# Softmax denominators: ScalarE evacuation and a transposed reciprocal on VectorE, with the lone-row masks moved from GpSimd to VectorE

A Trainium2 kernel in raw Bass, reviewed for correctness before it was run.

## The reference

~~~python
import numpy as np
import jax
import jax.numpy as jnp
def _softmax(x, axis=-1):
    return jax.nn.softmax(x, axis=axis)
def _gelu(x):
    return jax.nn.gelu(x, approximate=True)
def _silu(x):
    return jax.nn.silu(x)
def _sigmoid(x):
    return jax.nn.sigmoid(x)
def _layernorm(x, axis=-1, eps=1e-05):
    m = jnp.mean(x, axis=axis, keepdims=True)
    v = jnp.var(x, axis=axis, keepdims=True)
    return (x - m) / jnp.sqrt(v + eps)
def _scatter_add(tgt, idx, src, axis=0):
    return tgt.at[idx].add(src)
def _segment_sum(src, seg, n):
    return jax.ops.segment_sum(src, seg, n)
kernel_name = 'mk_adj_preln_d2_adj_r2_0a3ae3'
def setup_inputs(seed: int=0):
    np.random.seed(seed)
    _w = jnp.asarray
    def _rec_inputs():
        import jax
        import jax.numpy as jnp
        _gk = jax.random.key(seed)
        x = -9.806e-05 + 1 * jax.random.normal(jax.random.fold_in(_gk, 1), (4096, 64), jnp.float32)
        _a = jax.random.bernoulli(jax.random.fold_in(_gk, 2), 0.000976562, (4096, 4096))
        _a = jnp.logical_or(_a, jnp.swapaxes(_a, -1, -2))
        _a = jnp.logical_or(_a, jnp.eye(4096, dtype=bool))
        adj = _a.astype(jnp.int32)
        return (x, adj)
    x, adj = _rec_inputs()
    def _L0_gnn_setup():
        import jax, jax.numpy as jnp
        import numpy as np
        ALPHA = 0.2
        NEG_BIG = -9000000000000000.0
        key = jax.random.key(seed)
        k1, k2, k3, k4, k5 = jax.random.split(key, 5)
        N, M, F_in, F_out = (4096, 4096, 64, 64)
        item_embs = jax.random.normal(k1, (N, F_in), dtype=jnp.float32)
        entity_embs = jax.random.normal(k2, (M, F_in), dtype=jnp.float32)
        adj = jax.random.randint(k3, (N, M), 0, 2, dtype=jnp.int32)
        W = jax.random.normal(k4, (F_in, F_out), dtype=jnp.float32)
        a = jax.random.normal(k5, (2 * F_out, 1), dtype=jnp.float32)
        return {'item_embs': item_embs, 'entity_embs': entity_embs, 'adj': adj, 'W': W, 'a': a}
    _L0_gnn_all = _L0_gnn_setup()
    _L0_gnn_in = {k: v for k, v in _L0_gnn_all.items() if k in ('entity_embs', 'W', 'a')}
    del _L0_gnn_all
    def _L1_gnn_setup():
        import jax, jax.numpy as jnp
        import numpy as np
        N = 8192
        D = 64
        key = jax.random.key(seed)
        kx, ka = jax.random.split(key)
        x = jax.random.normal(kx, (N, D), dtype=jnp.float32)
        adj = jax.random.randint(ka, (N, N), 0, 2, dtype=jnp.int32)
        return {'x': x, 'adj': adj}
    _L1_gnn_all = _L1_gnn_setup()
    _L1_gnn_in = {k: v for k, v in _L1_gnn_all.items() if k in ()}
    del _L1_gnn_all
    return {'x': x, 'adj': adj, 'L0_gnn_entity_embs': _L0_gnn_in['entity_embs'], 'L0_gnn_W': _L0_gnn_in['W'], 'L0_gnn_a': _L0_gnn_in['a']}
def reference(x, adj, L0_gnn_entity_embs, L0_gnn_W, L0_gnn_a):
    import jax
    import jax.numpy as jnp
    def _L0_gnn_ref(item_embs, entity_embs, adj, W, a):
        import jax, jax.numpy as jnp
        import numpy as np
        ALPHA = 0.2
        NEG_BIG = -9000000000000000.0
        F_out = W.shape[1]
        Wh = item_embs @ W
        We = entity_embs @ W
        a1 = a[:F_out, 0]
        a2 = a[F_out:, 0]
        scores = (Wh @ a1)[:, None] + (We @ a2)[None, :]
        e = jnp.where(scores > 0, scores, ALPHA * scores)
        e = jnp.where(adj > 0, e, NEG_BIG)
        attention = jax.nn.softmax(e, axis=1)
        entity_emb_weighted = attention @ entity_embs
        h_prime = entity_emb_weighted + item_embs
        return jax.nn.elu(h_prime)
    def _L1_gnn_ref(x, adj):
        import jax, jax.numpy as jnp
        import numpy as np
        N = 8192
        D = 64
        a = (adj == 1).astype(x.dtype)
        return jnp.matmul(a, x) + x
    h = jnp.maximum(_layernorm(x, axis=-1), 0.0)
    x = x + _L0_gnn_ref(h, L0_gnn_entity_embs, adj, L0_gnn_W, L0_gnn_a)
    h = jnp.maximum(_layernorm(x, axis=-1), 0.0)
    x = x + _L1_gnn_ref(h, adj)
    return x
_drawn_inputs = setup_inputs
def setup_inputs(seed=0):
    import zlib
    import numpy as np
    out = dict(_drawn_inputs(seed))
    spreads = {}
    factors = {}
    for name, (base, spread) in spreads.items():
        noise = np.random.default_rng([zlib.crc32(name.encode()), seed]).standard_normal(out[name].shape)
        drawn = base * np.exp(spread * noise) if base else spread * noise
        out[name] = jnp.asarray(drawn.astype(out[name].dtype))
    for name, factor in factors.items():
        out[name] = (out[name] * factor).astype(out[name].dtype)
    return out
~~~

## The kernel before

This version passed the check below.

Parts that the change does not touch are left out, as marked.

~~~python
from contextlib import ExitStack
import concourse.bass as bass
from concourse import mybir
P = 128
F32 = mybir.dt.float32
BF16 = mybir.dt.bfloat16
FP8 = mybir.dt.float8e4
I32 = mybir.dt.int32
U16 = mybir.dt.uint16
U8 = mybir.dt.uint8
ALU = mybir.AluOpType
ACT = mybir.ActivationFunctionType
X = mybir.AxisListType.X
ALPHA = 0.2
EPS = 1e-5
HALF = 512
SUB = HALF // P
HALVES = (1, 1, 2, 2, 2)
CHUNK = 2048
RING = 22
YS = 4
LANDS = 3
TWO = 36
EARLY = 11
RATE = 1.6
LEAD = RING - 1
KC = 32
STEPS = 18
SHIFT = 13
BASE = 6
ROUND = 1.5 * 2.0 ** 23
FLOOR = 16.0
ORDER = ((0, 0), (0, 1), (1, 0), (1, 1), (2, 0), (2, 1), (3, 0), (3, 1), (0, 2), (0, 3), (1, 2), (1, 3),
         (2, 2), (2, 3), (3, 2), (3, 3), (0, 4), (0, 5), (1, 4), (1, 5), (2, 4), (2, 5), (3, 4), (3, 5),
         (0, 6), (0, 7), (1, 6), (1, 7), (2, 6), (2, 7), (3, 6), (3, 7))
PIECE_AT = (78, 82, 88, 92, 98, 102, 108, 112, 118, 122, 128, 132, 136, 140, 144, 148, 152, 156)
PIECES = len(PIECE_AT)
VISITS = (1, 3, 5, 7, 9)
OPENS = (0, 2, 4, 6, 8, 10, 12, 14, 16)
SHARED = 12
def graph_layers(nc, adj_t, xt, ent, w_t, a_cols, eye, out, edges_dram, part_dram, N, M, D):
    NB = len(HALVES)
    NH = N // HALF
    NP = NH // 2
    NT = M // P
    IT = N // P
    NQ = NT // 4
    first = [sum(HALVES[:b]) for b in range(NB + 1)]
    chunk0 = [f * NQ for f in first]
    NC = chunk0[NB]
    STEPS_ALL = NB * NT
    def width(b):
        return HALVES[b] * HALF
    def tiles(b):
        return 4 // HALVES[b]
    def block_of(q):
        return max(b for b in range(NB) if chunk0[b] <= q)
    def step_of(p):
        b = block_of(p)
# ... lines 60 to 66 left out
    def before(q):
        return max([r for r in range(q) if slot(r) == slot(q)], default=None)
    def code_at(q):
        p = (q - EARLY) / RATE
# ... lines 71 to 76 left out
    def sum_at(b, k):
        n = code_at(chunk0[b] + (k + 1) * HALVES[b] - 1) + 2
        return max(n, read_at(b - 1) + 2) if b >= 2 else n
    def read_at(b):
        return sum_at(b, NQ - 1) + 1
    TURN = [read_at(b + 1) - b * NT + d for b, d in ((0, 2), (1, 2), (2, 1), (3, 1))]
    LARGEST = [t + 2 for t in TURN]
    SHIFTS = [t + 3 for t in TURN]
    VROWS = [SHIFTS[0] + 2, SHIFTS[1] + 1, SHIFTS[2] + 1, SHIFTS[3] + 1]
    SROWS = [(11,), (17, 21), (16, 18), (16, 18)]
    FIN = [dict(inv=1, bc=3, t=4, e=7, xc=10, sq=11, var=13, vs=14, h=17, hi=18, mid=21)]
    FIN += [dict(inv=0, bc=2, t=3, e=5, xc=7, sq=8, var=9, vs=10, h=12, hi=13, mid=14)] * (NB - 2)
    LONE_AT = 6
    ctx = ExitStack()
    with ctx:
        def sb(name, shape, dt):
            return ctx.enter_context(nc.sbuf_tensor(name, shape, dt))
        def ps(name, shape, dt=F32):
            return ctx.enter_context(nc.psum_tensor(name, shape, dt))
        def sem(name):
            return ctx.enter_context(nc.semaphore(name))
# ... lines 98 to 101 left out
        s8b = sb("s8b", [P, 2, 2 * HALF], F32)
        vx = sb("vx", [P, 2, 2 * HALF], BF16)
        gmax = sb("gmax", [P, 2 * HALF], F32)
        xs = sb("xs", [P, NP, HALF], F32)
        h0 = sb("h0", [P, NP, HALF], F32)
        enta = sb("enta", [P, NT, D + 1], F32)
        h3 = sb("h3", [P, IT, 3 * D], BF16)
        gtab = sb("gtab", [P, NT, KC], BF16)
        num = sb("num", [P, HALF], F32)
        ta = sb("ta", [P, HALF], F32)
        tm = sb("tm", [P, HALF], F32)
        rs = sb("rs", [P, HALF], F32)
        rows = sb("rows", [P, HALF], F32)
        mats = sb("mats", [P, 4, P], F32)
        eyeb = sb("eyeb", [P, P], BF16)
# ... lines 117 to 151 left out
        mean2 = mean.rearrange("p (s d) -> p s d", s=2)[:, :, 0]
        inv = rows[D:P]
        lone = rows[0:3].bitcast(BF16)
        prod = am[:, 16:20].rearrange("p c n -> p (c n)").bitcast(F32)[:, 0:NT * D].rearrange(
            "p (t d) -> p t d", d=D)
# ... lines 157 to 176 left out
        rowp = pa[:, 3]
        def acc(h):
            return pb[:, h % 3]
        def gather(v):
# ... lines 181 to 196 left out
        consts = sem("consts")
        zeroed = sem("zeroed")
        eyeb_ready = sem("eyeb_ready")
        dve_chain = sem("dve_chain")
# ... lines 201 to 226 left out
        srow_ps = sem("srow_ps")
        s8_ready = sem("s8_ready")
        coded = sem("coded")
        masked = sem("masked")
        g_done = sem("g_done")
        gmax_ready = sem("gmax_ready")
        gt_ps = sem("gt_ps")
        um_ready = sem("um_ready")
        vd_ready = sem("vd_ready")
        vrow_ps = sem("vrow_ps")
        vx_ready = sem("vx_ready")
        lone_ready = sem("lone_ready")
        am_ready = sem("am_ready")
        y_made = sem("y_made")
        exp_done = sem("exp_done")
        pv_done = sem("pv_done")
        num_sb = sem("num_sb")
        inv_sb = sem("inv_sb")
        inv_ps = sem("inv_ps")
        t_ready = sem("t_ready")
        neg_ready = sem("neg_ready")
        expm_ready = sem("expm_ready")
        c_ready = sem("c_ready")
        xc_ps = sem("xc_ps")
        sq_ready = sem("sq_ready")
        var_ps = sem("var_ps")
        relu_ready = sem("relu_ready")
        var_sb = sem("var_sb")
        rstd_ready = sem("rstd_ready")
        hh_ready = sem("hh_ready")
        hn_ps = sem("hn_ps")
        hi_ready = sem("hi_ready")
        rest_ready = sem("rest_ready")
        mid_ready = sem("mid_ready")
        h_ready = sem("h_ready")
# ... lines 262 to 264 left out
        def unit_of(j):
            return max(b for b in range(NB) if first[b] <= j) + 1
        def lanes(b):
            return slice(first[b] % 2 * D, first[b] % 2 * D + HALVES[b] * D)
        def pair(b):
            return first[b] // 2
        def halved(b):
            at = slice(first[b] * SUB, first[b + 1] * SUB)
            return rs[:, 0:HALVES[b] * SUB * D].rearrange("p (t d) -> p t d", d=D), at
        block = ctx.enter_context(nc.Block())
        @block.sync
        def _(sp):
# ... lines 277 to 312 left out
            for q in range(NC):
                if q == TWO + 2:
                    store(TWO - 1)
                if before(q) is not None:
                    store(before(q))
                sp.dma_start(land[:, slot(q)], adj_t[q]).then_inc(landed[slot(q)], 16)
# ... lines 319 to 332 left out
        def _(pool):
            g = nc.gpsimd
            steps = [0]
            def link(ins):
                steps[0] += 1
                ins.then_inc(pool_chain, 1)
                pool.wait_ge(pool_chain, steps[0])
            g.iota(krow[:], [[1, KC]], base=0, channel_multiplier=0,
                   allow_small_or_imprecise_dtypes=True).then_inc(consts, 1)
# ... lines 342 to 348 left out
            g.memset(mhalf[:], -0.5).then_inc(consts, 1)
            g.memset(rows[:], 0.0).then_inc(zeroed, 1)
            g.memset(num[:], 0.0).then_inc(zeroed, 1)
            pool.wait_ge(consts, 6)
            pool.wait_ge(w1_sb, 1)
            g.tensor_tensor(w8[:], onesf[:], w1c[:].to_broadcast([P, P]), ALU.mult).then_inc(w8_ready, 1)
            pool.wait_ge(ld_eye, 16)
            link(g.tensor_tensor(w8s[:], w1c[:].to_broadcast([P, 2]), mean2, ALU.mult))
            g.tensor_scalar(w8s[:], w8s[:], float(D), 0.0, ALU.mult, ALU.add).then_inc(w8_ready, 1)
            def spread_out(p):
                pool.wait_ge(var0_sb, min(p, 1) + 1)
                link(g.tensor_scalar(rstd0[:, p], rstd0[:, p], 1.0, EPS, ALU.mult, ALU.add))
                link(g.tensor_tensor(rstd0[:, p], rstd0[:, p], mhalf[:], ALU.pow))
# ... lines 362 to 364 left out
            spread_out(0)
            pool.wait_ge(ld_ent, 16)
            w = NT // 2
            link(g.tensor_tensor(epart, enta[:, 0:w], enta[:, w:2 * w], ALU.add))
            while w > 2:
                w //= 2
                link(g.tensor_tensor(epart[:, 0:w], epart[:, 0:w], epart[:, w:2 * w], ALU.add))
            g.tensor_tensor(epart[:, 0], epart[:, 0], epart[:, 1], ALU.add).then_inc(epart_ready, 1)
            for p in range(1, NP):
                spread_out(p)
            pool.wait_ge(esum_sb, 1)
            def third(k, dst):
                return g.tensor_tensor(dst, esp[:, 0], eyef[:, k:k + 1].to_broadcast([P, D + 1]), ALU.mult)
            link(g.tensor_copy(esp[:, 0], esum[:, 0]))
            link(g.tensor_tensor(esum[:, 0], esum[:, 0], esp[:, 0], ALU.subtract))
            link(third(0, esp[:, 1]))
            link(g.tensor_copy(esp[:, 0], esum[:, 0]))
            link(g.tensor_tensor(esum[:, 0], esum[:, 0], esp[:, 0], ALU.subtract))
            link(third(1, esum[:, 1]))
            link(g.tensor_tensor(esp[:, 1], esp[:, 1], esum[:, 1], ALU.add))
            link(g.tensor_copy(esp[:, 0], esum[:, 0]))
            link(third(2, esum[:, 1]))
            g.tensor_tensor(esp[:, 1], esp[:, 1], esum[:, 1], ALU.add).then_inc(esp_ready, 1)
            def lone_rows(b):
                pool.wait_ge(vx_ready, first[b + 1])
                if b >= 1:
                    pool.wait_ge(pv_done, (b - 1) * NT + LONE_AT + 2)
                g.tensor_scalar(lone[:, 0:width(b)], vx[0:3, b % 2, 0:width(b)], -2.0 ** 126 * (1 - 2.0 ** -9), None,
                                ALU.is_le).then_inc(lone_ready, 1)
            def finish(b):
                p, r = pair(b), lanes(b)
                pool.wait_ge(t_ready, b + 1)
                link(g.tensor_tensor(ta[:], ta[:], h0[:, p], ALU.add))
                g.tensor_scalar(tm[:], ta[:], 0.0, None, ALU.min).then_inc(neg_ready, 1)
                link(g.tensor_scalar(ta[:], ta[:], 0.0, None, ALU.max))
                pool.wait_ge(expm_ready, b + 1)
                link(g.tensor_tensor(ta[:], ta[:], tm[:], ALU.add))
                g.tensor_tensor(xs[r, p], ta[r], xs[r, p], ALU.add).then_inc(c_ready, 1)
                pool.wait_ge(var_sb, b + 1)
                link(g.tensor_scalar(rstd[:], rstd[:], 1.0, EPS, ALU.mult, ALU.add))
                link(g.tensor_tensor(rstd[:], rstd[:], mhalf[:], ALU.pow))
                g.tensor_scalar(rstd[:], rstd[:], 0.5, 0.0, ALU.mult, ALU.add).then_inc(rstd_ready, 1)
                hh, at = halved(b)
                pool.wait_ge(hi_ready, b + 1)
                g.tensor_tensor(hh, hh, h3[:, at, 0:D], ALU.subtract).then_inc(rest_ready, 1)
                pool.wait_ge(mid_ready, b + 1)
                g.tensor_tensor(h3[:, at, 2 * D:3 * D], hh, h3[:, at, D:2 * D], ALU.subtract).then_inc(h_ready, 1)
            pool.wait_ge(zeroed, 2)
            lone_rows(0)
            for b in range(NB):
                if b + 1 < NB:
                    lone_rows(b + 1)
                finish(b)
        @block.scalar
        def _(act):
            sc = nc.scalar
            act.wait_ge(wrow_ps, 1)
            sc.copy(wrow[:], turned[:, 0:D]).then_inc(wrow_sb, 1)
            sc.activation(w1c[:], turned[:, D:D + 1], ACT.Copy, scale=1 - ALPHA).then_inc(w1_sb, 1)
            act.wait_ge(ld_eye, 16)
            sc.copy(eyeb[:], eyef).then_inc(eyeb_ready, 1)
            sc.activation(eye2[:], eyef, ACT.Copy, scale=2.0).then_inc(eyeb_ready, 1)
            def mask(q):
                act.wait_ge(coded, q + 1)
                if q == 15:
                    act.wait_ge(wrow_ps, 1)
                if q == 16:
                    act.wait_ge(tb_ready, 1)
                    act.wait_ge(esum_ps, 1)
                if q >= RING:
                    act.wait_ge(y_made, step_past(q - RING))
                sc.activation(am[:, q % RING], code[:, slot(q)], ACT.Sign).then_inc(masked, 1)
            def s_rows(b, h):
                i = h - first[b]
                act.wait_ge(srow_ps, h + 1)
                if b >= 2 and i == 0:
                    act.wait_ge(y_made, (b - 1) * NT)
                sc.copy(s8b[:, b % 2, i * HALF:(i + 1) * HALF], bank_s(b, i)).then_inc(s8_ready, 1)
            def v_rows(b, h):
                i = h - first[b]
                act.wait_ge(vrow_ps, h + 1)
                if b >= 2 and i == 0:
                    act.wait_ge(am_ready, chunk0[b - 1])
                    act.wait_ge(lone_ready, b - 1)
                sc.copy(vx[:, b % 2, i * HALF:(i + 1) * HALF], bank_s(b, i)).then_inc(vx_ready, 1)
            def numerator(h):
                b = max(b for b in range(NB) if first[b] <= h)
                act.wait_ge(pv_done, (b + 1) * NT)
                if b >= 1:
                    act.wait_ge(t_ready, b)
                else:
                    act.wait_ge(zeroed, 2)
                s = h % 2 * D
                sc.copy(num[s:s + D], acc(h)[0:D, :]).then_inc(num_sb, 1)
            def negatives(b):
                act.wait_ge(neg_ready, b + 1)
                sc.activation(tm[:], tm[:], ACT.Exp).then_inc(expm_ready, 1)
            def squares(b):
                act.wait_ge(xc_ps, b + 1)
                sc.activation(tm[:], turned, ACT.Square).then_inc(sq_ready, 1)
                sc.activation(ta[:], turned, ACT.Relu).then_inc(relu_ready, 1)
            def variances(b):
                act.wait_ge(var_ps, b + 1)
                if b >= 1:
                    act.wait_ge(hh_ready, b)
                sc.copy(rstd[:], rowp[:, 0:2 * SUB]).then_inc(var_sb, 1)
            def highs(b):
                hh, at = halved(b)
                act.wait_ge(hh_ready, b + 1)
                sc.copy(h3[:, at, 0:D], hh).then_inc(hi_ready, 1)
            def middles(b):
                hh, at = halved(b)
                act.wait_ge(rest_ready, b + 1)
                sc.copy(h3[:, at, D:2 * D], hh).then_inc(mid_ready, 1)
            def move_out(k):
                act.wait_ge(piece_done, VISITS[k] + 1)
                if k == 0:
                    act.wait_ge(stored[2], 16 * sum(slot(q) == 2 for q in range(NC)))
                else:
                    act.wait_ge(ev_stored, 16 * k)
                sc.copy(ev, pb[:, 3]).then_inc(ev_ready, 1)
                act.wait_ge(ev_ready, k + 1)
                act.dma_start(part_dram[:, k], ev).then_inc(ev_stored, 16)
            for p in range(NP):
                act.wait_ge(x0_ps, p + 1)
                sc.activation(yp[:, p, 0:HALF], pb[:, p], ACT.Square).then_inc(x0_sq, 1)
                sc.activation(h0[:, p], pb[:, p], ACT.Relu).then_inc(x0_relu, 1)
            def variances0(k, pairs):
                act.wait_ge(var0_ps, k)
                sc.copy(rstd0[:, pairs].rearrange("p u (s c) -> p u c s", s=2),
                        rowp[:, pairs.start * 2 * SUB:pairs.stop * 2 * SUB].rearrange("p (u c s) -> p u c s", c=SUB, s=2)
                        ).then_inc(var0_sb, 1)
# ... lines 497 to 502 left out
            act.wait_ge(esum_ps, 1)
            sc.copy(esum[:, 0], turned[:, 2 * D:3 * D + 1]).then_inc(esum_sb, 1)
            mask(NQ)
            v_rows(0, 0)
# ... lines 507 to 509 left out
            for n in range(STEPS_ALL):
                b, jt = n // NT, n % NT
                act.wait_ge(y_made, n + 1)
                y = yp[:, n % YS, 0:width(b)]
                sc.activation(y, y, ACT.Exp, bias=tbias[:, jt:jt + 1]).then_inc(exp_done, 1)
                if b >= 1:
                    f = FIN[b - 1]
                    for h in range(first[b - 1], first[b]):
                        if jt == f["inv"] + h - first[b - 1]:
                            numerator(h)
                    if jt == f["e"]:
# ... lines 521 to 538 left out
                for q in range(EARLY, NC):
                    if code_at(q) + 1 == n:
                        mask(q)
            for h in range(first[NB - 1], NH):
                numerator(h)
            negatives(NB - 1)
# ... lines 545 to 553 left out
        def _(dve):
# ... lines 555 to 560 left out
            def codes(q):
                dve.wait_ge(landed[slot(q)], 16 * uses(q))
                if before(q) is not None:
                    dve.wait_ge(stored[slot(q)], 16 * (uses(q) - 1))
                    dve.wait_ge(masked, before(q) + 1)
# ... lines 566 to 576 left out
            link(v.tensor_reduce(tcol[:], prod, X, ALU.add))
            v.tensor_reduce(m2[:, 0:1], tcol[:], X, ALU.max)
            link(v.tensor_reduce(m2[:, 2:3], tcol[:], X, ALU.min))
            v.tensor_scalar(m2[:, 1:2], m2[:, 2:3], -1.0, None, ALU.mult).then_inc(m2_ready, 1)
            v.tensor_scalar(t8neg[:], tcol[:], ALPHA - 1.0, None, ALU.mult)
            codes(0)
            dve.wait_ge(m2t_ps, 1)
            link(v.tensor_reduce(r2[:], turned[0:2, 2 * P:3 * P], X, ALU.max))
            v.tensor_scalar(d2[:], eyef[0:2, 0:2], r2[:], None, ALU.mult).then_inc(d2_ready, 1)
            codes(1)
            dve.wait_ge(lim_ps, 1)
            link(v.tensor_copy(lim[:, 0:2], turned[:, 3 * P:3 * P + 2]))
            link(v.tensor_tensor(lim[:, 2:3], lim[:, 0:1], lim[:, 1:2], ALU.add))
            link(v.tensor_scalar(lim[:, 2:3], lim[:, 2:3], 1e-30, None, ALU.max))
            link(v.reciprocal(lim[:, 3:4], lim[:, 2:3]))
            link(v.tensor_scalar(lim[:, 4:5], lim[:, 3:4], KC - 1.0, None, ALU.mult))
            link(v.tensor_scalar(kq[:, 0], tcol[:], lim[:, 1:2], lim[:, 4:5], ALU.add, ALU.mult))
            link(v.tensor_scalar(kq[:, 1], kq[:, 0], ROUND, None, ALU.add))
            link(v.tensor_scalar(kq[:, 2], kq[:, 1], ROUND, None, ALU.subtract))
            link(v.tensor_tensor(kq[:, 3], kq[:, 0], kq[:, 2], ALU.subtract))
            link(v.tensor_scalar(kq[:, 1], kq[:, 3], 0.5, float(STEPS), ALU.add, ALU.mult))
            link(v.tensor_scalar(kq[:, 0], kq[:, 1], ROUND, None, ALU.add))
            link(v.tensor_scalar(kq[:, 1], kq[:, 0], ROUND, None, ALU.subtract))
            v.tensor_scalar(pw[:], kq[:, 1], SHIFT * 2.0 ** 23, BASE * 2.0 ** 23, ALU.mult, ALU.add)
            dve.wait_ge(consts, 6)
# ... lines 602 to 605 left out
            codes(2)
            link(v.tensor_scalar(lim[:, 5:6], lim[:, 2:3], 1.0 / ((KC - 1.0) * STEPS), None, ALU.mult))
            link(v.tensor_scalar(lim[:, 6:7], lim[:, 5:6], -1.5 * STEPS + 0.5 - BASE / SHIFT + 0.05, None, ALU.mult))
            link(v.tensor_tensor(lim[:, 7:8], lim[:, 6:7], lim[:, 1:2], ALU.subtract))
            link(v.tensor_scalar(lim[:, 8:9], lim[:, 7:8], -ALPHA, 0.0, ALU.mult, ALU.max))
            link(v.tensor_scalar(lim[:, 9:10], lim[:, 8:9], FLOOR, None, ALU.add))
            v.tensor_scalar(tbias[:], tcol[:], lim[:, 9:10], None, ALU.add).then_inc(tb_ready, 1)
            codes(3)
            for p in range(NP):
                normed(p)
                codes(4 + p)
            def read_sums(b):
                W = width(b)
                sums = pa[:, 0:HALVES[b]].rearrange("p k i -> p (k i)").bitcast(I32)
                dve.wait_ge(g_done, (b + 1) * NQ)
                if b >= 1:
                    dve.wait_ge(gt_ps, first[b])
                link(v.tensor_scalar(gmax[:, 0:W], sums, wk[:], None, ALU.min))
                v.scalar_tensor_tensor(out=gmax[:, 0:W], in0=sums, scalar=2.0 ** -23 / SHIFT, in1=gmax[:, 0:W],
                                       op0=ALU.mult, op1=ALU.add).then_inc(gmax_ready, 1)
            def largest(b, h):
                i = h - first[b]
                dve.wait_ge(gt_ps, h + 1)
                v.tensor_reduce(um[:, i * SUB:(i + 1) * SUB], bank_t(b, i).rearrange("p (c k) -> p c k", k=P),
                                X, ALU.max).then_inc(um_ready, 1)
            def shifts(b):
                s = HALVES[b] * SUB
                dve.wait_ge(um_ready, first[b + 1])
                dve.wait_ge(s_col, 1)
# ... lines 635 to 637 left out
                link(v.scalar_tensor_tensor(out=vq[:, 2, 0:s], in0=vq[:, 0, 0:s], scalar=ALPHA, in1=vq[:, 1, 0:s],
                                            op0=ALU.mult, op1=ALU.max))
                link(v.tensor_scalar(vb[:, 0, 0:s], vq[:, 2, 0:s], -1.0, lim[:, 9:10], ALU.mult, ALU.subtract))
                link(v.scalar_tensor_tensor(out=vb[:, 1, 0:s], in0=vq[:, 3, 0:s], scalar=-8.0, in1=vb[:, 0, 0:s],
                                            op0=ALU.add, op1=ALU.max))
                link(v.tensor_tensor(vb[:, 2, 0:s].bitcast(U16), vb[:, 1, 0:s].bitcast(U16),
                                     unit[:, 0:s].bitcast(U16), ALU.bitwise_xor))
                if b >= 1:
                    dve.wait_ge(vrow_ps, first[b])
                v.tensor_tensor(vd[:, 0:s], eyeb[:].unsqueeze(1).to_broadcast([P, s, P]),
                                vb[:, 2, 0:s].unsqueeze(2).to_broadcast([P, s, P]), ALU.mult).then_inc(vd_ready, 1)
            def put_shift(b, c):
                q = chunk0[b] + c
                if c == 0:
                    dve.wait_ge(vx_ready, first[b + 1])
                at = am[:, q % RING].bitcast(U16).rearrange("p (t i) -> p t i", t=tiles(b))
                v.tensor_tensor(at, at, vx[:, b % 2, 0:width(b)].bitcast(U16).unsqueeze(1).to_broadcast(
                    [P, tiles(b), width(b)]), ALU.bitwise_xor).then_inc(am_ready, 1)
            def inverse(h):
                b = max(b for b in range(NB) if first[b] <= h)
                dve.wait_ge(pv_done, (b + 1) * NT)
                if b >= 1:
                    dve.wait_ge(inv_ps, b)
                else:
                    dve.wait_ge(zeroed, 2)
                s = D + h % 2 * 32
                v.reciprocal(rows[s:s + 1], acc(h)[D:D + 1, :]).then_inc(inv_sb, 1)
            def weighted(b):
                dve.wait_ge(inv_ps, b + 1)
                dve.wait_ge(num_sb, first[b + 1])
                if b >= 1:
                    dve.wait_ge(hn_ps, b)
                v.tensor_tensor(ta[:], num[:], turned, ALU.mult).then_inc(t_ready, 1)
            def normed_again(b):
                m = HALVES[b]
                s = first[b] % 2
                dve.wait_ge(hn_ps, b + 1)
                dve.wait_ge(rstd_ready, b + 1)
                if b >= 1:
                    dve.wait_ge(h_ready, b)
                hh, at = halved(b)
                v.tensor_tensor(hh.rearrange("p (s c) d -> p c s d", s=m),
                                turned.rearrange("p (c s d) -> p c s d", c=SUB, d=D)[:, :, s:s + m],
                                rstd[:].rearrange("p (c s) -> p c s", s=2)[:, :, s:s + m].unsqueeze(3).to_broadcast(
                                    [P, SUB, m, D]), ALU.mult).then_inc(hh_ready, 1)
            codes(NQ)
            dve.wait_ge(s8c_ps, 1)
            v.tensor_copy(s8c[:].rearrange("p (u s c) -> p u c s", s=2, c=SUB),
                          pb[:, 3, 0:IT].rearrange("p (u c s) -> p u c s", s=2, c=SUB)).then_inc(s_col, 1)
            dve.wait_ge(eyeb_ready, 2)
            read_sums(0)
            codes(NQ + 1)
            largest(0, 0)
            shifts(0)
            codes(NQ + 2)
            put_shift(0, 0)
            for n in range(STEPS_ALL):
                b, jt = n // NT, n % NT
                W = width(b)
                T = tiles(b)
                c = jt // T
                if jt == 0:
                    dve.wait_ge(s8_ready, first[b + 1])
                if jt % T == 0:
                    dve.wait_ge(am_ready, chunk0[b] + c + 1)
                if n >= YS:
                    dve.wait_ge(pv_done, n - YS + 1)
                v.scalar_tensor_tensor(out=yp[:, n % YS, 0:W], in0=s8b[:, b % 2, 0:W], scalar=t8neg[:, jt:jt + 1],
                                       in1=am[:, (chunk0[b] + c) % RING, jt % T * W:(jt % T + 1) * W],
                                       op0=ALU.max, op1=ALU.add).then_inc(y_made, 1)
                if jt % T == T // 2 - 1 and c + 1 < HALVES[b] * NQ:
                    put_shift(b, c + 1)
                if b >= 1:
                    f = FIN[b - 1]
                    for h in range(first[b - 1], first[b]):
                        if jt == f["inv"] + h - first[b - 1]:
                            inverse(h)
                    if jt == f["t"]:
                        weighted(b - 1)
                    if jt == f["h"]:
                        normed_again(b - 1)
                for q in range(EARLY, NC):
                    if code_at(q) == n:
                        codes(q)
                if b + 1 < NB:
                    if n == read_at(b + 1):
                        read_sums(b + 1)
                    for h in range(first[b + 1], first[b + 2]):
                        if jt == LARGEST[b]:
                            largest(b + 1, h)
                    if jt == SHIFTS[b]:
                        shifts(b + 1)
                    if jt == NT - 1:
                        put_shift(b + 1, 0)
            for h in range(first[NB - 1], NH):
                inverse(h)
            weighted(NB - 1)
            def add_part(k):
                p = ORDER[VISITS[k]][0]
                return v.tensor_tensor(xs[:, p], xs[:, p], parts[:, k], ALU.add)
            dve.wait_ge(parts_in, 16)
            dve.wait_ge(xc_ps, NB - 1)
            link(add_part(0))
            link(add_part(1))
            link(add_part(2))
            link(add_part(4))
            normed_again(NB - 1)
            dve.wait_ge(c_ready, NB)
            dve.wait_ge(xc_ps, NB)
            link(add_part(3))
            for p in range(NP):
                dve.wait_ge(piece_done, 26 + 2 * p)
                v.scalar_tensor_tensor(out=yp[:, p, 0:HALF], in0=gather(24 + 2 * p), scalar=-1.0, in1=xs[:, p],
                                       op0=ALU.add, op1=ALU.add).then_inc(out_ready, 1)
        @block.tensor
        def _(pe):
# ... lines 754 to 784 left out
            def s_rows(b, h):
# ... lines 786 to 788 left out
                if b >= 1:
                    pe.wait_ge(vx_ready, first[b])
                    pe.wait_ge(s8_ready, first[b])
                if b >= 2:
# ... lines 793 to 796 left out
            def biggest(b, k):
                m, T, W = HALVES[b], tiles(b), width(b)
                pe.wait_ge(masked, chunk0[b] + (k + 1) * m)
                if b >= 1 and k == 0:
# ... lines 801 to 809 left out
            def turn(b, h):
# ... lines 811 to 816 left out
                    pe.wait_ge(um_ready, first[b])
                for c in range(SUB):
                    mm = t.transpose(bank_t(b, i)[:, c * P:(c + 1) * P],
                                     gmax[:, i * HALF + c * P:i * HALF + (c + 1) * P], eyef)
                mm.then_inc(gt_ps, 1)
            def v_rows(b, h):
                i = h - first[b]
                pe.wait_ge(vd_ready, b + 1)
                pe.wait_ge(um_ready, first[b + 1])
                t.matmul(bank_s(b, i), onesb[:], vd[:, i * SUB:(i + 1) * SUB].rearrange("p c k -> p (c k)"),
                         start=True, stop=True).then_inc(vrow_ps, 1)
            def lone_rows(b, h):
                i = h - first[b]
                pe.wait_ge(esp_ready, 1)
                pe.wait_ge(lone_ready, b + 1)
                t.matmul(acc(h)[0:D + 1, :], esp[0:3, 1], lone[:, i * HALF:(i + 1) * HALF], start=False, stop=False)
            def spread(b):
                pe.wait_ge(inv_sb, first[b + 1])
                if b + 1 < NB:
                    pe.wait_ge(vx_ready, first[b + 2])
                else:
                    pe.wait_ge(hh_ready, b)
                t.matmul(turned, pick[D:P], inv, start=True, stop=True).then_inc(inv_ps, 1)
            def centred(b):
                pe.wait_ge(c_ready, b + 1)
                t.matmul(turned, centre, xs[:, pair(b)], start=True, stop=True).then_inc(xc_ps, 1)
            def variance_again(b):
                pe.wait_ge(sq_ready, b + 1)
                pe.wait_ge(relu_ready, b + 1)
                for c in range(SUB):
                    mm = t.matmul(rowp[:, 2 * c:2 * c + 2], tm[:, c * P:(c + 1) * P], mean2, start=True, stop=True)
                mm.then_inc(var_ps, 1)
                for c in range(SUB):
                    mm = t.transpose(turned[:, c * P:(c + 1) * P], ta[:, c * P:(c + 1) * P], eyef)
                mm.then_inc(hn_ps, 1)
            def neighbours(v, i):
                p, j = ORDER[v]
                jt = j * SUB + i
                if i == 0:
                    pe.wait_ge(edges_in[v], 32 if p == 0 else 16)
                    pe.wait_ge(h_ready, unit_of(j))
                    if v == 0:
                        pe.wait_ge(s_col, 1)
                    elif v - 1 in VISITS:
                        pe.wait_ge(ev_ready, VISITS.index(v - 1) + 1)
                    if v == 12:
                        pe.wait_ge(gmax_ready, NB)
                    if v == 16:
                        pe.wait_ge(num_sb, first[NB - 2] + 2)
                        pe.wait_ge(inv_sb, first[NB - 2] + 2)
                opens = v in OPENS
                closes = (v in VISITS or j == NH - 1) and i == SUB - 1
                for k in range(3):
                    for s in range(2):
                        mm = t.matmul(gather(v)[s * D:(s + 1) * D, :], h3[:, jt, k * D:(k + 1) * D],
                                      edges(v)[:, i, s * HALF:(s + 1) * HALF].bitcast(FP8),
                                      start=(opens and i == 0 and k == 0),
                                      stop=(closes and k == 2 and not (p == j // 2 and s == j % 2)),
                                      tile_position=(0, s * D))
                    if p == j // 2:
                        s = j % 2
                        mm = t.matmul(gather(v)[s * D:(s + 1) * D, i * P:(i + 1) * P], h3[:, jt, k * D:(k + 1) * D], eye2[:],
                                      start=False, stop=(closes and k == 2), tile_position=(0, s * D))
                if i == SUB - 1:
                    mm.then_inc(piece_done, 1)
            for p in range(NP):
                variance(p)
# ... lines 884 to 907 left out
            for n in range(STEPS_ALL):
# ... lines 909 to 918 left out
                        centred(b - 1)
                    if jt == f["var"]:
                        variance_again(b - 1)
                if b + 1 < NB:
                    for i, h in enumerate(range(first[b + 1], first[b + 2])):
                        if jt == SROWS[b][i]:
                            s_rows(b + 1, h)
                        if jt == TURN[b]:
                            turn(b + 1, h)
                        if jt == VROWS[b]:
                            v_rows(b + 1, h)
                pe.wait_ge(exp_done, n + 1)
                for h in range(first[b], first[b + 1]):
                    i = h - first[b]
                    if jt == 0:
                        if h >= 3:
                            pe.wait_ge(num_sb, h - 2)
                            pe.wait_ge(inv_sb, h - 2)
                    mm = t.matmul(acc(h)[0:D + 1, :], enta[:, jt], yp[:, n % YS, i * HALF:(i + 1) * HALF],
                                  start=(jt == 0), stop=(jt == NT - 1))
                mm.then_inc(pv_done, 1)
                if jt == LONE_AT:
                    for h in range(first[b], first[b + 1]):
                        lone_rows(b, h)
                for v, at in enumerate(PIECE_AT):
                    if at <= n < at + SUB:
                        neighbours(v, n - at)
            def pieces(tiles_of):
                for k in tiles_of:
                    neighbours(PIECES + k // SUB, k % SUB)
            pieces(range(0, 3))
            spread(NB - 1)
            pieces(range(3, 10))
            centred(NB - 1)
            pieces(range(10, 13))
            variance_again(NB - 1)
            pieces(range(13, (len(ORDER) - PIECES) * SUB))
def kernel(x, adj, L0_gnn_entity_embs, L0_gnn_W, L0_gnn_a):
# ... lines 957 to 959 left out
    N, D = x.shape
    M = adj.shape[1]
    NT, NP = M // P, N // HALF // 2
    parts = []
    r = 0
    for m in HALVES:
        t = 4 // m
        a = np.asarray(adj)[r:r + m * HALF].reshape(m * HALF, NT // t, t, P).transpose(1, 3, 2, 0)
# ... lines 968 to 971 left out
    side = np.arange(P) // D
    same = (side[:, None] == side[None, :]).astype(np.float32)
    pick = np.zeros((P, P), np.float32)
    pick[D, 0:D] = 1.0
# ... lines 976 to 986 left out
    ins = {k: nc.dram_tensor(k, v.shape, mybir.dt.from_np(v.dtype), kind="ExternalInput").ap()
           for k, v in arrays.items()}
    out = nc.dram_tensor("out", (NP, P, HALF), F32, kind="ExternalOutput").ap()
    edges_dram = nc.dram_tensor("edges_dram", (P, M * N // P), U8, kind="Internal").ap()
    part_dram = nc.dram_tensor("part_dram", (P, len(VISITS), HALF), F32, kind="Internal").ap()
# ... lines 992 to 996 left out
~~~

## The change

The per-half `inverse(h)`, which took a reciprocal of a single PSUM partition over 512 columns, becomes one `inverses(b)` per block. ScalarE copies each denominator row into `rows` next to the numerator. VectorE then turns the 64 rows in 32x32 blocks into unused space in `gmax`, takes the reciprocal of 16 columns on 64 lanes, and turns the result back for the `spread` matmul. `lone_rows` moves from the Pool queue to VectorE, so the masks no longer wait behind `finish`, and the PSUM accumulators are released by `num_sb` alone.

~~~diff
--- before.py
+++ after.py
@@ -240,8 +240,9 @@
         y_made = sem("y_made")
         exp_done = sem("exp_done")
         pv_done = sem("pv_done")
         num_sb = sem("num_sb")
+        den_sb = sem("den_sb")
         inv_sb = sem("inv_sb")
         inv_ps = sem("inv_ps")
         t_ready = sem("t_ready")
         neg_ready = sem("neg_ready")
@@ -384,14 +385,8 @@
             link(g.tensor_tensor(esp[:, 1], esp[:, 1], esum[:, 1], ALU.add))
             link(g.tensor_copy(esp[:, 0], esum[:, 0]))
             link(third(2, esum[:, 1]))
             g.tensor_tensor(esp[:, 1], esp[:, 1], esum[:, 1], ALU.add).then_inc(esp_ready, 1)
-            def lone_rows(b):
-                pool.wait_ge(vx_ready, first[b + 1])
-                if b >= 1:
-                    pool.wait_ge(pv_done, (b - 1) * NT + LONE_AT + 2)
-                g.tensor_scalar(lone[:, 0:width(b)], vx[0:3, b % 2, 0:width(b)], -2.0 ** 126 * (1 - 2.0 ** -9), None,
-                                ALU.is_le).then_inc(lone_ready, 1)
             def finish(b):
                 p, r = pair(b), lanes(b)
                 pool.wait_ge(t_ready, b + 1)
                 link(g.tensor_tensor(ta[:], ta[:], h0[:, p], ALU.add))
@@ -408,13 +403,9 @@
                 pool.wait_ge(hi_ready, b + 1)
                 g.tensor_tensor(hh, hh, h3[:, at, 0:D], ALU.subtract).then_inc(rest_ready, 1)
                 pool.wait_ge(mid_ready, b + 1)
                 g.tensor_tensor(h3[:, at, 2 * D:3 * D], hh, h3[:, at, D:2 * D], ALU.subtract).then_inc(h_ready, 1)
-            pool.wait_ge(zeroed, 2)
-            lone_rows(0)
             for b in range(NB):
-                if b + 1 < NB:
-                    lone_rows(b + 1)
                 finish(b)
         @block.scalar
         def _(act):
             sc = nc.scalar
@@ -453,10 +444,13 @@
                 if b >= 1:
                     act.wait_ge(t_ready, b)
                 else:
                     act.wait_ge(zeroed, 2)
-                s = h % 2 * D
-                sc.copy(num[s:s + D], acc(h)[0:D, :]).then_inc(num_sb, 1)
+                s = h % 2
+                if b >= 1:
+                    act.wait_ge(inv_ps, b)
+                sc.copy(rows[D + s * 32:D + s * 32 + 1], acc(h)[D:D + 1, :]).then_inc(den_sb, 1)
+                sc.copy(num[s * D:(s + 1) * D], acc(h)[0:D, :]).then_inc(num_sb, 1)
             def negatives(b):
                 act.wait_ge(neg_ready, b + 1)
                 sc.activation(tm[:], tm[:], ACT.Exp).then_inc(expm_ready, 1)
             def squares(b):
@@ -652,17 +646,23 @@
                     dve.wait_ge(vx_ready, first[b + 1])
                 at = am[:, q % RING].bitcast(U16).rearrange("p (t i) -> p t i", t=tiles(b))
                 v.tensor_tensor(at, at, vx[:, b % 2, 0:width(b)].bitcast(U16).unsqueeze(1).to_broadcast(
                     [P, tiles(b), width(b)]), ALU.bitwise_xor).then_inc(am_ready, 1)
-            def inverse(h):
-                b = max(b for b in range(NB) if first[b] <= h)
-                dve.wait_ge(pv_done, (b + 1) * NT)
-                if b >= 1:
-                    dve.wait_ge(inv_ps, b)
+            def lone_rows(b):
+                dve.wait_ge(vx_ready, first[b + 1])
+                if b >= 1:
+                    dve.wait_ge(pv_done, (b - 1) * NT + LONE_AT + 2)
                 else:
                     dve.wait_ge(zeroed, 2)
-                s = D + h % 2 * 32
-                v.reciprocal(rows[s:s + 1], acc(h)[D:D + 1, :]).then_inc(inv_sb, 1)
+                v.tensor_scalar(lone[:, 0:width(b)], vx[0:3, b % 2, 0:width(b)], -2.0 ** 126 * (1 - 2.0 ** -9), None,
+                                ALU.is_le).then_inc(lone_ready, 1)
+            def inverses(b):
+                dve.wait_ge(den_sb, first[b + 1])
+                turn32 = gmax[D:P, 0:HALF]
+                cols = turn32.rearrange("p (c k) -> p c k", k=32)[:, :, 0:1]
+                link(v.transpose(turn32, inv))
+                link(v.reciprocal(cols, cols))
+                v.transpose(inv, turn32).then_inc(inv_sb, 1)
             def weighted(b):
                 dve.wait_ge(inv_ps, b + 1)
                 dve.wait_ge(num_sb, first[b + 1])
                 if b >= 1:
@@ -690,8 +690,9 @@
             largest(0, 0)
             shifts(0)
             codes(NQ + 2)
             put_shift(0, 0)
+            lone_rows(0)
             for n in range(STEPS_ALL):
                 b, jt = n // NT, n % NT
                 W = width(b)
                 T = tiles(b)
@@ -708,11 +709,10 @@
                 if jt % T == T // 2 - 1 and c + 1 < HALVES[b] * NQ:
                     put_shift(b, c + 1)
                 if b >= 1:
                     f = FIN[b - 1]
-                    for h in range(first[b - 1], first[b]):
-                        if jt == f["inv"] + h - first[b - 1]:
-                            inverse(h)
+                    if jt == f["inv"] + HALVES[b - 1]:
+                        inverses(b - 1)
                     if jt == f["t"]:
                         weighted(b - 1)
                     if jt == f["h"]:
                         normed_again(b - 1)
@@ -727,11 +727,11 @@
                             largest(b + 1, h)
                     if jt == SHIFTS[b]:
                         shifts(b + 1)
                     if jt == NT - 1:
+                        lone_rows(b + 1)
                         put_shift(b + 1, 0)
-            for h in range(first[NB - 1], NH):
-                inverse(h)
+            inverses(NB - 1)
             weighted(NB - 1)
             def add_part(k):
                 p = ORDER[VISITS[k]][0]
                 return v.tensor_tensor(xs[:, p], xs[:, p], parts[:, k], ALU.add)
@@ -830,9 +830,9 @@
                 pe.wait_ge(esp_ready, 1)
                 pe.wait_ge(lone_ready, b + 1)
                 t.matmul(acc(h)[0:D + 1, :], esp[0:3, 1], lone[:, i * HALF:(i + 1) * HALF], start=False, stop=False)
             def spread(b):
-                pe.wait_ge(inv_sb, first[b + 1])
+                pe.wait_ge(inv_sb, b + 1)
                 if b + 1 < NB:
                     pe.wait_ge(vx_ready, first[b + 2])
                 else:
                     pe.wait_ge(hh_ready, b)
@@ -862,9 +862,8 @@
                     if v == 12:
                         pe.wait_ge(gmax_ready, NB)
                     if v == 16:
                         pe.wait_ge(num_sb, first[NB - 2] + 2)
-                        pe.wait_ge(inv_sb, first[NB - 2] + 2)
                 opens = v in OPENS
                 closes = (v in VISITS or j == NH - 1) and i == SUB - 1
                 for k in range(3):
                     for s in range(2):
@@ -932,9 +931,8 @@
                     i = h - first[b]
                     if jt == 0:
                         if h >= 3:
                             pe.wait_ge(num_sb, h - 2)
-                            pe.wait_ge(inv_sb, h - 2)
                     mm = t.matmul(acc(h)[0:D + 1, :], enta[:, jt], yp[:, n % YS, i * HALF:(i + 1) * HALF],
                                   start=(jt == 0), stop=(jt == NT - 1))
                 mm.then_inc(pv_done, 1)
                 if jt == LONE_AT:
~~~

## The check

The check is the build for the chip, then a run in the instruction-level simulator with its race detector on. The run must end, and the outputs must be finite and agree with the reference within bounds. The ways it can end:

A. it passes
B. a data race: two accesses to the same memory (SBUF, PSUM or DRAM) that nothing orders, a PSUM bank conflict among them
C. a semaphore race: a wait that different increments can meet, or an increment or clear that is not ordered with a wait and can change what the wait sees
D. deadlock or hang: instructions wait on each other for ever, whether the build finds the cycle, the simulator stops, or the run times out
E. NaN or inf turns up in an output or on the way
F. wrong values: finite, but they differ from the reference by more than the check allows
G. a read of memory that was never written or still holds another tile's data, or an access out of bounds
H. the build refuses the kernel: no space, an operand or instruction that the hardware rules do not allow, or a check of the builder such as low-precision accumulation
I. the chip stops the program with an error

## The review, before the run

**Values in `inv`, block by block (least trusted).** `g.memset(rows[:], 0.0)` leaves partitions 64 to 127 at zero. `HALVES = (1, 1, 2, 2, 2)`, so block 0 holds only h = 0. `numerator(0)` has s = 0 and writes `rows[64]` alone, so `rows[96]` is still zero when `inverses(0)` runs at n = 34.

`link(v.transpose(turn32, inv))` transposes 32x32 blocks. Partitions 64–95 get the denominators in column 0 of each block, and partitions 96–127 get zeros there. `cols` is `[:, :, 0:1]` over all 64 partitions, so `v.reciprocal(cols, cols)` computes 1/0 = inf on 32 lanes by 16 columns. The transpose back puts inf into all 512 columns of `rows[96]`.

`spread(0)` is `t.matmul(turned, pick[D:P], inv, ...)`, which contracts all 64 partitions. For an output lane m < 64 the sum contains `pick[96, m] * inf`. The weight should be 0 there, since lanes 0–63 take partition 64, and 0·inf is NaN. Any nonzero weight would still give inf.

`weighted(0)` multiplies `num` by this, and `finish(0)` carries it into `xs[0:64, 0]`. From there it reaches `h3` and the neighbour sums. The old code wrote the reciprocal only to `rows[s:s + 1]`, so the idle row stayed 0 and contributed nothing. No clamp, seed of 1 or narrower partition range protects block 0.

From block 1 on the values are finite. `rows[96]` is overwritten by h = 1, while `rows[64]` holds the old inverse and flips back to a denominator. Blocks 2–4 write both rows.

**`rows[D:P]` ordering: safe.**
- ACT writes after `zeroed` ≥ 2 (b = 0) or `inv_ps` ≥ b.
- DVE reads after `den_sb` ≥ `first[b + 1]`, that is 1, 2, 4, 6, 8 for one increment per half.
- PE reads after `inv_sb` ≥ b + 1, with one increment per block.
- The next ACT write waits for the `inv_ps` that follows that read.

**`gmax` as scratch: safe.** PE reads it in `turn(b+1)`, and DVE's `largest` waits for `gt_ps` of every half before the next block begins. `inverses` runs at jt 2, 1, 2, 2. `SROWS` must precede `VROWS` on the shared bank, which puts `read_sums` for the next block well after these steps. `weighted` waits on `inv_ps`, which closes the scratch's last use before `read_sums` rewrites it. The dependent steps inside `inverses` are linked.

**`acc(h)` in PSUM: safe.** ACT is now the only reader. The denominator copy precedes the numerator copy on the same in-order engine, so `num_sb` covers both. Dropping the `inv_sb` waits before accumulator reuse and at v == 16 is therefore sound.

**`lone`: safe.** It is written at jt = 31 of the previous block. `pv_done` ≥ (b−1)·32+8 lies after the earlier lone matmuls, which are issued after jt = 6. PE waits for `lone_ready` ≥ b + 1 at jt 6. `v_rows` on ACT needs `lone_ready` ≥ b − 1, already reached. Block 0 waits for `zeroed`. `rows[0:3]` does not overlap `rows[64:128]`.

**Deadlock: none found.** For b = 2 and 3, `inverses` and `spread` share jt 2, but DVE at that step needs only `pv_done` up to n − 2. `numerator` is issued at jt inv and inv + 1, before the DVE wait. The new `inv_ps` wait is no stronger than the existing `t_ready` wait.

**Build: probably fine.** The fp32 transposes are 64 by 512, both multiples of 32, with equal shapes starting at partition 64. The Trainium skill's VectorE page describes this transpose as working on independent 32x32 blocks. ACT's one-partition writes start at 64 and 96.

Chances: A 4%, B 3%, C 1%, D 2%, E 83%, F 3%, G 1%, H 3%, I 0%.
Forecast: E.

## The result

The version produced NaN or inf.

~~~text
NonfiniteError: gmax has 512 nonfinite elements, 1.5625%
~~~

## The repair

A later version passed the same check. Against the failing version:

~~~diff
--- before.py
+++ after.py
@@ -342,19 +342,20 @@
                    allow_small_or_imprecise_dtypes=True).then_inc(consts, 1)
             for k in range(P // KC):
                 link(g.iota(wk[k * KC:(k + 1) * KC], [[0, 1]], base=1, channel_multiplier=1,
                             allow_small_or_imprecise_dtypes=True))
             g.tensor_scalar(wk[:], wk[:], float(STEPS), 0.0, ALU.mult, ALU.add).then_inc(consts, 1)
             g.memset(onesf[:], 1.0).then_inc(consts, 1)
             g.memset(onesb[:], 1.0).then_inc(consts, 1)
             g.memset(unit[:], 1.0).then_inc(consts, 1)
             g.memset(mhalf[:], -0.5).then_inc(consts, 1)
-            g.memset(rows[:], 0.0).then_inc(zeroed, 1)
+            link(g.memset(rows[:], 0.0))
+            link(g.memset(rows[D + 32:D + 33], 1.0))
             g.memset(num[:], 0.0).then_inc(zeroed, 1)
             pool.wait_ge(consts, 6)
             pool.wait_ge(w1_sb, 1)
             g.tensor_tensor(w8[:], onesf[:], w1c[:].to_broadcast([P, P]), ALU.mult).then_inc(w8_ready, 1)
             pool.wait_ge(ld_eye, 16)
             link(g.tensor_tensor(w8s[:], w1c[:].to_broadcast([P, 2]), mean2, ALU.mult))
             g.tensor_scalar(w8s[:], w8s[:], float(D), 0.0, ALU.mult, ALU.add).then_inc(w8_ready, 1)
             def spread_out(p):
                 pool.wait_ge(var0_sb, min(p, 1) + 1)
@@ -438,19 +439,19 @@
                     act.wait_ge(am_ready, chunk0[b - 1])
                     act.wait_ge(lone_ready, b - 1)
                 sc.copy(vx[:, b % 2, i * HALF:(i + 1) * HALF], bank_s(b, i)).then_inc(vx_ready, 1)
             def numerator(h):
                 b = max(b for b in range(NB) if first[b] <= h)
                 act.wait_ge(pv_done, (b + 1) * NT)
                 if b >= 1:
                     act.wait_ge(t_ready, b)
                 else:
-                    act.wait_ge(zeroed, 2)
+                    act.wait_ge(zeroed, 1)
                 s = h % 2
                 if b >= 1:
                     act.wait_ge(inv_ps, b)
                 sc.copy(rows[D + s * 32:D + s * 32 + 1], acc(h)[D:D + 1, :]).then_inc(den_sb, 1)
                 sc.copy(num[s * D:(s + 1) * D], acc(h)[0:D, :]).then_inc(num_sb, 1)
             def negatives(b):
                 act.wait_ge(neg_ready, b + 1)
                 sc.activation(tm[:], tm[:], ACT.Exp).then_inc(expm_ready, 1)
             def squares(b):
@@ -646,19 +647,19 @@
                     dve.wait_ge(vx_ready, first[b + 1])
                 at = am[:, q % RING].bitcast(U16).rearrange("p (t i) -> p t i", t=tiles(b))
                 v.tensor_tensor(at, at, vx[:, b % 2, 0:width(b)].bitcast(U16).unsqueeze(1).to_broadcast(
                     [P, tiles(b), width(b)]), ALU.bitwise_xor).then_inc(am_ready, 1)
             def lone_rows(b):
                 dve.wait_ge(vx_ready, first[b + 1])
                 if b >= 1:
                     dve.wait_ge(pv_done, (b - 1) * NT + LONE_AT + 2)
                 else:
-                    dve.wait_ge(zeroed, 2)
+                    dve.wait_ge(zeroed, 1)
                 v.tensor_scalar(lone[:, 0:width(b)], vx[0:3, b % 2, 0:width(b)], -2.0 ** 126 * (1 - 2.0 ** -9), None,
                                 ALU.is_le).then_inc(lone_ready, 1)
             def inverses(b):
                 dve.wait_ge(den_sb, first[b + 1])
                 turn32 = gmax[D:P, 0:HALF]
                 cols = turn32.rearrange("p (c k) -> p c k", k=32)[:, :, 0:1]
                 link(v.transpose(turn32, inv))
                 link(v.reciprocal(cols, cols))
                 v.transpose(inv, turn32).then_inc(inv_sb, 1)
~~~

## Which parts matter

Each of these was run through the same check:

- only the part of the repair at lines 351 to 351 (from `g.memset(rows[:], 0.0).then_inc(zeroed, 1)`) of the failing version: deadlocked ("DeadlockException: Deadlock detected! / simulate(): machine quiescent with 25 timeline(s) still parked — deadlock: /   core 0 I-1405: parked on SemWait { wait: SyncWait { sync_type: semaphore, id: 146, ant_name: Some("zeroed"), wait_mode: sem_ge_imm, wait_value: Some(2), wait_reg: None }, receive_overhead_ns: 7 }")
- only the part of the repair at lines 447 to 447 (from `act.wait_ge(zeroed, 2)`) of the failing version: produced NaN or inf, as before
- only the part of the repair at lines 655 to 655 (from `dve.wait_ge(zeroed, 2)`) of the failing version: produced NaN or inf, as before
- the repair without its part at lines 351 to 351 (from `g.memset(rows[:], 0.0).then_inc(zeroed, 1)`) of the failing version: produced NaN or inf, as before
- the repair without its part at lines 447 to 447 (from `act.wait_ge(zeroed, 2)`) of the failing version: deadlocked ("DeadlockException: Deadlock detected! / simulate(): machine quiescent with 18 timeline(s) still parked — deadlock: /   core 0 I-136: parked on SemWait { wait: SyncWait { sync_type: semaphore, id: 177, ant_name: Some("coded"), wait_mode: sem_ge_imm, wait_value: Some(26), wait_reg: None }, receive_overhead_ns: 0 }")
- the repair without its part at lines 655 to 655 (from `dve.wait_ge(zeroed, 2)`) of the failing version: deadlocked ("DeadlockException: Deadlock detected! / simulate(): machine quiescent with 25 timeline(s) still parked — deadlock: /   core 0 I-1405: parked on SemWait { wait: SyncWait { sync_type: semaphore, id: 146, ant_name: Some("zeroed"), wait_mode: sem_ge_imm, wait_value: Some(2), wait_reg: None }, receive_overhead_ns: 7 }")

## Why

**The fault.** `inverses(b)` takes the reciprocal of a denominator row that block 0 does not have. Three lines combine:

- `g.memset(rows[:], 0.0).then_inc(zeroed, 1)` clears all of `rows`.
- `sc.copy(rows[D + s * 32:D + s * 32 + 1], acc(h)[D:D + 1, :])` fills one partition per half: 64 for even h, 96 for odd h.
- `link(v.reciprocal(cols, cols))` always covers both groups of 32 lanes.

`HALVES = (1, 1, 2, 2, 2)`, so block 0 holds only h = 0. `numerator(0)` writes `rows[64]`, and `rows[96]` is still zero. The wait `dve.wait_ge(den_sb, first[b + 1])` asks for 1 in block 0, which is correct for one half and says nothing about the other row. `NT` is 32, `FIN[0]` has `inv=1` and `HALVES[0]` is 1, so `inverses(0)` runs at jt = 2 of block 1, which is n = 34.

**The arithmetic of the message.** The first transpose works on separate 32x32 blocks. For each of the 16 blocks in partitions 96–127, row 96 becomes column 0 over 32 lanes. `cols` picks exactly that column, so 32 × 16 = 512 zeros are inverted to inf. The message says "gmax has 512 nonfinite elements, 1.5625%". 512 is 1.5625% of 32768, which is 64 × 512, the extent of `turn32`. That fits the second transpose reading `turn32`, although the message names no instruction. The old `inverse(h)` inverted only `acc(h)[D:D + 1, :]`, so the idle row stayed zero and finite.

**The repair.** `link(g.memset(rows[D + 32:D + 33], 1.0))` puts 1 in the absent denominator. Its inverse is 1, and it stays 1 until `numerator(1)` overwrites the row with block 1's denominators. This is a cure, because the idle row no longer reaches the reciprocal as zero. The idle lanes multiply `num[64:128]`, which is still zero from its memset, so they yield zero.

The two wait changes do not touch the inf. They belong to the new count. `link` increments `pool_chain`, so neither memset of `rows` increments `zeroed`, and only the memset of `num` still does. The final value is 1. `link` also makes the Pool queue wait for both `rows` memsets before that last one, so `zeroed` ≥ 1 covers all three.

The runs of parts agree:

- Either wait change alone, or both without the seed, gives NaN or inf as before.
- The seed alone deadlocks on `zeroed` with wait value 2. The Pool queue raises it once, before its `consts` wait, and DVE's `lone_rows(0)`, placed before its main loop, asks for 2. No later increment is printed.
- Leaving out only the DVE change gives the same parked instruction, I-1405.
- Leaving out only the ACT change leaves `numerator(0)` waiting for 2 at n = 33, after that step's exponential. DVE then cannot pass `den_sb` ≥ 1 at n = 34. The printed line, a wait on `coded` for 26, would be a consequence of that stall.

A smaller repair would link the first memset and give the seed memset `.then_inc(zeroed, 1)`, leaving both waits at 2. Not run.

**Not settled.** The failing run stopped at `gmax`, so the later spread of inf through `spread` and `weighted` was not observed. The rest of `pick` lies in omitted lines.

## On a chip

Very probably real harm: by the code, inf in `rows[96]` enters the 64-row contraction `t.matmul(turned, pick[D:P], inv, ...)`, where ordinary floating-point arithmetic gives NaN against a zero weight or inf against a nonzero one, and block 0's rows of `xs` are computed from it. This rests on the code and that arithmetic; no skill page says what the chip returns for 1/0 or 0·inf, and no chip run is shown.

## The review in hindsight

The forecast and the cause were right. The deciding step was to set `HALVES[0] = 1` against the reach of `cols`: "block 0 holds only h = 0" and "`cols` is `[:, :, 0:1]` over all 64 partitions". From these the review predicted inf on "32 lanes by 16 columns", which is exactly the 512 in the message, at the first use. It also compared the old code, which never inverted the idle row, and named the missing "seed of 1", which is the repair.

It followed the inf through `spread`, `weighted` and `xs`. The check stopped earlier, in `gmax`, so that tail was not exercised, though nothing shown contradicts it.

The areas it called safe kept their code in the version that passed, apart from the `zeroed` threshold. One argument there was thin: that `read_sums` comes "well after" `inverses` was inferred from `SROWS` and `VROWS` without a number. The firmer support was the `inv_ps` wait, which it also gave, though that too needs `weighted` to come before `read_sums` in the VectorE queue.

## What to carry to other kernels

When a reciprocal over single rows becomes one over a fixed-size group, list which rows are written on the first trip and on every short trip. A row cleared to zero adds nothing in a matmul against finite weights, but here it became inf under a reciprocal, so absent divisors need a finite nonzero seed such as 1 or a clamp, or must be kept out of the reciprocal. The inverse of a seed is not zero, so also check what it adds further on; here `num` was zero on those lanes. When such a seed changes which instruction increments a semaphore, recount the final value against every wait: here the seed alone turned a nonfinite result into a deadlock.
